# A change to a kernel

A Trainium2 kernel in raw Bass. Each change is traced through the code before it is run; then its result is given, and at the end why.

## The inputs

From the reference program:

~~~python
kernel_name = 'mk_flamingo_gated_d2_seqx_r8_8a2b3d'
~~~

The reference program's inputs, by name, type and shape:

~~~text
x: float32 [16, 64, 256]
ctx_1024: float32 [16, 64, 128]
mask_BxS2_bf1: bool [16, 64]
g_xattn: float32 [2]
g_ffn: float32 [2]
L0_xattn_Wq: float32 [256, 256]
L0_xattn_bq: float32 [256]
L0_xattn_Wk: float32 [128, 256]
L0_xattn_bk: float32 [256]
L0_xattn_Wv: float32 [128, 256]
L0_xattn_bv: float32 [256]
L0_xattn_Wkv_dca: float32 [128, 512]
L0_xattn_bkv_dca: float32 [512]
L0_xattn_qn_w: float32 [16]
L0_xattn_qn_b: float32 [16]
L0_xattn_kn_w: float32 [16]
L0_xattn_kn_b: float32 [16]
L0_xattn_kn_dca_w: float32 [16]
L0_xattn_kn_dca_b: float32 [16]
L0_xattn_Wo: float32 [256, 256]
L0_xattn_bo: float32 [256]
L0_ffn_gate_w: float32 [16, 256]
L0_ffn_Wg: float32 [16, 256, 64]
L0_ffn_Wu: float32 [16, 256, 64]
L0_ffn_Wd: float32 [16, 64, 256]
L0_ffn_sWg: float32 [256, 64]
L0_ffn_sWu: float32 [256, 64]
L0_ffn_sWd: float32 [64, 256]
L0_ffn_shared_gate_w: float32 [256, 1]
L1_xattn_Wq: float32 [256, 2048]
L1_xattn_Wk: float32 [128, 1024]
L1_xattn_Wv: float32 [128, 1024]
L1_xattn_Wo: float32 [2048, 256]
L1_ffn_lut: float32 [16]
L1_ffn_gate_idx: int32 [688, 256]
L1_ffn_up_idx: int32 [688, 256]
L1_ffn_down_idx: int32 [256, 688]
~~~

## The kernel

This version passes the check below. Parts that the changes do not touch are left out, as marked.

~~~python
from contextlib import ExitStack
import numpy as np
import concourse.bass as bass
from concourse import mybir
ALU = mybir.AluOpType
ACT = mybir.ActivationFunctionType
F32 = mybir.dt.float32
F32R = mybir.dt.float32r
BF16 = mybir.dt.bfloat16
I32 = mybir.dt.int32
U32 = mybir.dt.uint32
U8 = mybir.dt.uint8
AX = mybir.AxisListType.X
P = 128
B, S, D = 16, 64, 256
DV = 128
GROUPS = 4
TG = B * S // GROUPS
BG = TG // S
TILES = TG // P
DC = D // P
H0, HD0 = 16, 16
DCA = 16
MAIN = S - DCA
PARTS = ((0, MAIN), (MAIN, S))
PAIRS0 = 4
E, F, TOPK = 16, 64, 4
EC = E * F // P
NL = E + 2
# ... lines 30 to 32 left out
HG = H1 // GROUPS
# ... lines 34 to 41 left out
NVEC = D + D
NVK = 2 * D
NCOL = 6
NWA = 2 * DC * D + 4 * D
NWC = DC * D + 2 * D
GB = 2 * DC * 4 * F + 2 * D
NWS = DC * 2 * F + D + DC * NL
GCW = HG * D + HG // 2 * 2 * DV + HG * D
NCONST = P + 2 + E
NSEL = (EC + 1) * P
LOWER = 32
class Signal:
    def __init__(self, sem, per_group):
        self.sem, self.per_group, self.n, self.base = sem, per_group, 0, 0
# ... lines 56 to 58 left out
    def up(self):
        self.n += 1
        return self.sem, 1
    def at(self, g, n):
        return self.sem, g * self.per_group + (n + self.base)
    def last(self, g):
        return self.sem, self.n + self.base
def build(nc, a):
    ctx = ExitStack()
    with ctx:
        def sb(name, shape, dt=F32):
            return ctx.enter_context(nc.sbuf_tensor(name, shape, dt))[:]
        def sem(name):
            return ctx.enter_context(nc.semaphore(name))
        def signals(phase, **per_group):
            return {k: Signal(sem(f"{phase}_{k}"), n) for k, n in per_group.items()}
        ps = ctx.enter_context(nc.psum_tensor("ps", [P, 8, 512], F32))[:]
# ... lines 76 to 79 left out
        ident, parity = const[:, 0:P], const[:, P:P + 2]
# ... lines 81 to 87 left out
        mask_rows = sb("mask_rows", [P, 2, TG], BF16)
        ones_row = sb("ones_row", [P, P], BF16)
        mask_n8 = sb("mask_n8", [P, GROUPS * TILES], U8)
        mask_n = sb("mask_n", [P, GROUPS * TILES])
# ... lines 92 to 96 left out
        xT_hi = sb("xT_hi", [P, DC, TG], F32R)
        xT_lo = sb("xT_lo", [P, DC, TG], F32R)
        shared_r = sb("shared_r", [P, 2 * NWA], F32R)
        wB_hi = sb("wB_hi", [P, GROUPS * GB], F32R)
        wB_lo = sb("wB_lo", [P, GROUPS * GB], F32R)
# ... lines 102 to 109 stand in the diff
        wN_hi = sb("wN_hi", [P, H1, D], F32R)
        wN_lo = sb("wN_lo", [P, H1, D], F32R)
        work = sb("work", [P, 7800])
        workr = sb("workr", [P, 8 * TG + NSEL], F32R)
# ... lines 114 to 120 left out
        def split_tokens(v):
            return v.rearrange("p c n -> p (c n)")
        def bc_last(v, n):
            return v.unsqueeze(2).broadcast_to([v.shape[0], v.shape[1], n])
        def bc_mid(v, n):
            return v.unsqueeze(1).broadcast_to([v.shape[0], n, v.shape[1]])
# ... lines 127 to 130 left out
        wA_hi, wA_lo = shared_r[:, 0:NWA], shared_r[:, NWA:2 * NWA]
# ... lines 132 to 140 left out
        def wS(w):
# ... lines 142 to 152 left out
        waited = sem("waited")
        const_in, gates_in, x0_in, x_in, ctxT_in, vec_in, lut_in, mask_in = (
            sem(n) for n in ("const_in", "gates_in", "x0_in", "x_in", "ctxT_in", "vec_in", "lut_in", "mask_in"))
        wA1_in, wA2_in, wS_in, sel_in, setup_pool, setup_act, setup_dve, out_done = (
            sem(n) for n in ("wA1_in", "wA2_in", "wS_in", "sel_in", "setup_pool", "setup_act", "setup_dve", "out_done"))
# ... lines 158 to 173 stand in the diff
                     h3=CH, h_hi=CH, h_lo=CH, out_done=1, x_done=TILES, join_done=4, join_hi=4, join_lo=4)
        B_prep_in = sem("B_prep_in")
        C = signals("C", mask_ready=2, ctx_masked=TILES, cx_hi=1, cx_lo=1, q_done=2 * PAIRS1, q_ready=2 * PAIRS1,
                    scores_done=4, maxed=4, shifted=4, exp_ready=4, summed=4, recip_ready=4, probs_ready=4,
                    pT_done=4, pT_hi=4, pT_lo=4, z_done=2 * BG, z_hi=2 * BG, z_lo=2 * BG, out_done=2, x_done=2,
                    bits=4 * 3, level1=8 * 3, chosen=3 * 3, dec_hi=3, dec_lo=3)
        C_nat_in, C_idx_in = sem("C_nat_in"), sem("C_idx_in")
        Dp = signals("D", gu_done=FC, tanh_ready=FC, h1=FC, h3=FC, h_hi=FC, h_lo=FC, out_done=1,
                     x_done=TILES)
        free_at_start = [s.start_at(n) for s, n in ((A["x_done"], 1), (Bp["x_done"], 1), (C["x_done"], 1),
                                                    (Dp["x_done"], 1), (Bp["join_lo"], 1), (Bp["h2"], 3), (Dp["h3"], 3))]
# ... lines 185 to 211 left out
        def front_norm_act(act, f, g):
            act.wait_ge(*A["offset_ready"].at(f - 1, TILES))
            act.wait_ge(*front["xT_done"].at(f, 0))
            for t in range(TILES):
                nc.scalar.activation(xn[:, t, :], x[:, g * TILES + t, :], ACT.Identity, scale=rstd[:, t:t + 1],
                                     bias=offset[:, t:t + 1]).then_inc(*front["xn_ready"].up())
        def turn(src, to):
            for c in range(DC):
                for t in range(TILES):
                    last = nc.tensor.transpose(ps[:, to, c * TG + t * P:c * TG + (t + 1) * P],
                                               src[:, t, c * P:(c + 1) * P], ident)
            return last
        def front_pe(pe, f, to):
            pe.wait_ge(*front["xn_ready"].at(f, TILES))
            turn(xn, to).then_inc(*front["xT_done"].up())
        def front_upper(act, f, to, hi=xT_hi):
            act.wait_ge(*front["xT_done"].at(f, 1))
            nc.scalar.copy(split_tokens(hi), ps[:, to, :]).then_inc(*front["hi_ready"].up())
        def front_lower(dve, f, to, hi=xT_hi, lo=xT_lo):
            dve.wait_ge(*front["hi_ready"].at(f, 1))
            nc.vector.tensor_tensor(split_tokens(lo), ps[:, to, :], split_tokens(hi).bitcast(F32),
                                    ALU.subtract).then_inc(*front["lo_ready"].up())
# ... lines 234 to 238 left out
        def mm3(out, l_hi, l_lo, r_hi, r_lo, start, stop, loose=False):
            for i, (l, r) in enumerate(((l_hi, r_hi), (l_hi, r_lo), (l_lo, r_hi))):
                last = nc.tensor.matmul(out, l, r, start=start and i == 0, stop=stop and i == 2)
            return last
        take = carver(workA)
        qk = take(TILES * 2 * D)
        qk4 = qk.rearrange("p (t k n) -> p t k n", t=TILES, k=2)
        heads = qk.rearrange("p (h n) -> p h n", n=HD0)
# ... lines 247 to 262 stand in the diff
        ctxm = [take_r(TG).rearrange("p (b n) -> p b n", b=BG) for _ in range(4)]
# ... lines 264 to 271 stand in the diff
        def kv_bank(t):
            return ps[:, KV + t, :]
        def pe_A_kv_main(pe, n, t):
# ... lines 275 to 277 left out
            m = [c.rearrange("p b n -> p (b n)")[:, t * P:(t + 1) * P] for c in ctxm]
            mm3(kv_bank(t), m[0], m[1], wkv_hi, wkv_lo, True, False)
        def pe_A_kv_last(pe, t):
# ... lines 281 to 289 stand in the diff
                    tok = slice(t * P, (t + 1) * P)
                    for i, (l, r) in enumerate(((l_hi, r_hi), (l_hi, r_lo), (l_lo, r_hi))):
# ... lines 292 to 306 stand in the diff
                if k:
                    pe.wait_ge(*A["v_ready"].at(n, 2))
                for c in range(DC):
                    for t in range(TILES):
# ... lines 311 to 326 stand in the diff
            for c in range(2):
                o = ps[:, 2 * t + c, :].rearrange("p (k n) -> p k n", n=S)
                for i, (lo, hi) in enumerate(PARTS):
                    first = 16 * i + 8 * c
                    last = nc.tensor.matmul(o[:, :, lo:hi], ident_A, bc_last(neg_maxA[:, t, first:first + 8], hi - lo),
                                            start=False, stop=True, skip_group_check=True)
            last.then_inc(*A["shifted"].up())
        def act_A_ctx(act, n):
            for i, (lo, hi) in enumerate(PARTS):
                nc.scalar.copy(ctxm[2 * i][:, :, lo:hi], ctx_rows(n, lo, hi)).then_inc(*A["ctx_hi"].up())
        def act_A_square_k(act, n):
# ... lines 338 to 347 stand in the diff
            nc.scalar.activation(sq4[:, :, 0, :], ps[:, Q_BANK, :].rearrange("p (t n) -> p t n", t=TILES),
                                 ACT.Square).then_inc(*A["squared"].up())
        def act_A_guess(act, n):
            act.wait_ge(*A["grp_var"].at(n, 1))
            nc.scalar.activation(gln, gvar, ACT.Ln).then_inc(*A["act"].up())
            act.wait_ge(*A["act"].at(n, 1))
            nc.scalar.activation(guess, gln, ACT.Exp, scale=-0.5).then_inc(*A["grp_guess"].up())
        def act_A_qk(act, n):
            act.wait_ge(*A["qT_done"].at(n, 1))
            for h in range(2):
                nc.scalar.activation(qx[:, :, h, :], ps[:, QT, :].rearrange("p (k n) -> p k n", n=S), ACT.Identity,
                                     scale=q_scale[:, h:h + 1], bias=q_shift[:, h:h + 1]
                                     ).then_inc(*A["qx_ready"].up())
        def dve_A_ctx(dve, n):
            for i, (lo, hi) in enumerate(PARTS):
                dve.wait_ge(*A["ctx_hi"].at(n, i + 1))
                nc.vector.tensor_tensor(ctxm[2 * i + 1][:, :, lo:hi], ctx_rows(n, lo, hi),
                                        ctxm[2 * i][:, :, lo:hi].bitcast(F32), ALU.subtract
                                        ).then_inc(*A["ctx_lo"].up())
        def dve_A_var(dve, n):
# ... lines 368 to 371 left out
            nc.vector.tensor_scalar(gvar, gssq, 1.0 / HD0, 1e-6, ALU.mult, ALU.add).then_inc(*A["grp_var"].up())
        def dve_A_scale(dve, n):
            dve.wait_ge(*A["grp_guess"].at(n, 1))
            nc.vector.tensor_tensor(gsq, guess, guess, ALU.mult).then_inc(*A["dve"].up())
            dve.wait_ge(*A["dve"].at(n, 2))
            nc.vector.scalar_tensor_tensor(out=gfix, in0=gsq, scalar=-0.5, in1=gvar, op0=ALU.mult,
                                           op1=ALU.mult).then_inc(*A["dve"].up())
            dve.wait_ge(*A["dve"].at(n, 3))
            nc.vector.scalar_tensor_tensor(out=grs, in0=gfix, scalar=1.5, in1=guess, op0=ALU.add,
                                           op1=ALU.mult).then_inc(*A["dve"].up())
# ... lines 382 to 409 stand in the diff
            for k in range(8):
# ... lines 411 to 432 stand in the diff
                                 scale=HD0 ** -0.5).then_inc(*A["exp_ready"].up())
        def act_A_probs(act, g, t):
# ... lines 435 to 456 stand in the diff
                                        ALU.max, negate=True).then_inc(*A["maxed"].up())
        def dve_A_sum(dve, g, t):
            dve.wait_ge(*A["exp_ready"].at(g, t + 1))
            for i, (lo, hi) in enumerate(PARTS):
                nc.vector.tensor_reduce(smA[:, t, 16 * i:16 * i + 16], probs[:, t, :, lo:hi], AX,
                                        ALU.add).then_inc(*A["summed"].up())
            dve.wait_ge(*A["summed"].at(g, 2 * t + 2))
            nc.vector.reciprocal(rcA[:, t, :], smA[:, t, :]).then_inc(*A["recip_ready"].up())
            dve.wait_ge(*A["recip_ready"].at(g, t + 1))
            v = probs[:, t, :, MAIN:S]
# ... lines 467 to 473 stand in the diff
            xg = x[:, g * TILES:(g + 1) * TILES, :]
            nc.vector.scalar_tensor_tensor(out=xg, in0=ps[:, OUT_A, :].rearrange("p (t n) -> p t n", t=TILES),
                                           scalar=tg[:, 0:1], in1=xg, op0=ALU.mult,
                                           op1=ALU.add).then_inc(*A["x_done"].up())
        def pool_A_scale(pool, g, t):
            pool.wait_ge(*A["recip_ready"].at(g, t + 1))
            v = probs[:, t, :, 0:MAIN]
            nc.gpsimd.tensor_tensor(v, v, bc_last(rcA[:, t, 0:16], MAIN), ALU.mult).then_inc(*A["probs_ready"].up())
        def pool_A_prep(pool, g, half):
            pool.wait_ge(*A["prep_hi"].at(g, 1))
            r = slice(half * GB // 2, (half + 1) * GB // 2)
            nc.gpsimd.tensor_tensor(wB_lo[:, bass.ds(g * GB, GB)][:, r], stage[:, r],
                                    wB_hi[:, bass.ds(g * GB, GB)][:, r].bitcast(F32), ALU.subtract
                                    ).then_inc(*A["prep_lo"].up())
        def keep_warm(n, bank):
            for _ in range(n):
                nc.tensor.matmul(ps[:, bank, :], shared_r[:, 0:P], shared_r[:, 0:512], start=True, stop=True)
        def pe_A_start(pe):
# ... lines 492 to 536 stand in the diff
                pe_A_out(pe, g - 1)
            if more:
                pe.wait_ge(*front["lo_ready"].at(g + 2, 1))
# ... lines 540 to 605 stand in the diff
            def centre(v, first, n):
                h, mean = v.rearrange("p (h n) -> p h n", n=HD0), gsum[:, 0:n]
                nc.vector.tensor_reduce(mean, h, AX, ALU.add).then_inc(centred, 1)
                dve.wait_ge(centred, first + 1)
                nc.vector.tensor_scalar(mean, mean, 1.0 / HD0, None, ALU.mult).then_inc(centred, 1)
                dve.wait_ge(centred, first + 2)
                nc.vector.tensor_tensor(h, h, bc_last(mean, HD0), ALU.subtract).then_inc(centred, 1)
                dve.wait_ge(centred, first + 3)
            dve.wait_ge(wA1_in, 16)
# ... lines 615 to 638 stand in the diff
            dve.wait_ge(lut_in, 16)
# ... lines 640 to 666 stand in the diff
                dve_A_scale(dve, n)
            if g:
                dve_A_add(dve, g - 1)
            if more:
                dve_A_k(dve, n)
            if n + 1 < GROUPS:
                if g:
# ... lines 674 to 684 stand in the diff
            if g:
                pool_A_prep(pool, g, 0)
            pool_A_scale(pool, g, 0)
# ... lines 688 to 691 left out
        def sp_A(sp, g):
            sp.dma_start(stage[:, 0:GB], a["wB"][bass.ds(g, 1)].rearrange("o p n -> p (o n)")).then_inc(A_prep_in, 16)
# ... lines 694 to 697 left out
        take = carver(work)
# ... lines 699 to 706 left out
        take_r = carver(workr)
# ... lines 708 to 710 left out
        sel = take_r((EC + 1) * P).rearrange("p (k n) -> p k n", k=EC + 1)
# ... lines 712 to 717 left out
        JOIN = ((wM_hi, wM_lo), (wM_hi, wM_lo), (wN_hi, wN_lo), (wN_hi, wN_lo))
# ... lines 719 to 809 left out
        def act_B(act, g):
            def tanh(k):
                act.wait_ge(*Bp["gu_done"].at(g, k + 1))
                n = rows_B(k)
                nc.scalar.activation(th[k % 3][0:n], gate_of(k)[0:n], ACT.Tanh,
                                     scale=0.5).then_inc(*Bp["tanh_ready"].up())
# ... lines 816 to 842 left out
        def dve_B(dve, g):
# ... lines 844 to 858 left out
            def join(r):
                dve.wait_ge(*Bp["join_hi"].at(g, r + 1))
                hi, lo = (w[:, bass.ds(g * HG + 2 * (r % 2), 2), :] for w in JOIN[r])
# ... lines 862 to 933 left out
        take = carver(work)
# ... lines 935 to 939 left out
        take_r = carver(workr)
# ... lines 941 to 1173 left out
        def dve_C(dve, g, more):
# ... lines 1175 to 1178 left out
                nc.vector.tensor_reduce(neg_max[:, n, :], sc, AX, ALU.max, negate=True).then_inc(*C["maxed"].up())
# ... lines 1180 to 1182 left out
                nc.vector.tensor_reduce(smC[:, n, :], pC[:, s], AX, ALU.add).then_inc(*C["summed"].up())
                dve.wait_ge(*C["summed"].at(g, n + 1))
                nc.vector.reciprocal(rcC[:, n, :], smC[:, n, :]).then_inc(*C["recip_ready"].up())
            def lower_probs(u):
                for s in range(2):
                    dve.wait_ge(*C["pT_hi"].at(g, 2 * u + s + 1))
                    lo, hi = (v.rearrange("p t (j n) -> p t j n", j=PAIRS1)[:, :, 2 * s:2 * s + 2, :]
# ... lines 1190 to 1198 left out
            def add(u):
# ... lines 1200 to 1268 left out
        def pool_C(pool, g):
            def scale(u):
# ... lines 1271 to 1318 left out
        take = carver(work)
        fth, fh1, fh3 = ([take(TG) for _ in range(3)] for _ in range(3))
        take_r = carver(workr)
# ... lines 1322 to 1327 left out
        def pe_D_gate_up(pe, g, k):
            hi, lo = xT_D(g)
# ... lines 1330 to 1363 left out
        def act_D_tanh(act, g, k):
            n = rows_D(k)
            act.wait_ge(*Dp["gu_done"].at(g, k + 1))
            nc.scalar.activation(fth[k % 3][0:n], gate_of(k)[0:n], ACT.Tanh,
                                 scale=0.5).then_inc(*Dp["tanh_ready"].up())
# ... lines 1369 to 1421 left out
        def sp_D(sp, g):
            sp.wait_ge(*Dp["x_done"].at(g, TILES))
# ... lines 1424 to 1427 left out
        def _(sp):
            xr = a["x"].rearrange("t p n -> p t n")
            sp.dma_start(stage[:, 0:NWC], a["wA"][:, 0:NWC]).then_inc(wA1_in, 16)
            sp.dma_start(x[:, 0:TILES, :], xr[:, 0:TILES, :]).then_inc(x0_in, 16)
            sp.dma_start(stage[:, NWC:NWA], a["wA"][:, NWC:NWA]).then_inc(wA2_in, 16)
# ... lines 1433 to 1453 stand in the diff
            for g in range(GROUPS):
                sp_B(sp, g)
            sp_C_start(sp)
# ... lines 1457 to 1463 left out
        def _(pe):
            pe.wait_ge(const_in, 16)
            pe_A_start(pe)
            for g in range(GROUPS):
                pe_A(pe, g, g + 1 < GROUPS)
# ... lines 1469 to 1475 stand in the diff
            pe.wait_ge(*Bp["x_done"].at(GROUPS, 0))
            pe.wait_ge(ident_ready, 1)
            pe_C_start(pe)
# ... lines 1479 to 1481 left out
            for g in range(GROUPS):
                pe_D(pe, g, g + 1 < GROUPS)
        @block.scalar
# ... lines 1485 to 1495 stand in the diff
            act_A_start(act)
            for g in range(GROUPS):
                act_A(act, g, g + 1 < GROUPS)
            act_A_upper(act, GROUPS - 1)
            act.wait_ge(*A["x_done"].at(GROUPS, 0))
            for g in range(GROUPS):
                act_B(act, g)
            act.wait_ge(setup_dve, 6)
            act.wait_ge(*Bp["x_done"].at(GROUPS, 0))
            nc.scalar.copy(ident_r, ident).then_inc(ident_ready, 1)
# ... lines 1506 to 1512 left out
        def _(dve):
# ... lines 1514 to 1526 left out
            for w in pad:
                nc.vector.memset(w, 0.0).then_inc(setup_dve, 1)
            dve.wait_ge(mask_cleared, 1)
# ... lines 1530 to 1535 left out
                dve_D(dve, g, g + 1 < GROUPS)
        @block.gpsimd
# ... lines 1538 to 1547 stand in the diff
            pool.wait_ge(*A["x_done"].at(GROUPS, 0))
            for g in range(GROUPS):
                pool_B(pool, g)
            pool.wait_ge(setup_dve, 6)
            pool.wait_ge(*Bp["x_done"].at(GROUPS, 0))
# ... lines 1553 to 1560 left out
def laid_out(i):
# ... lines 1562 to 1574 left out
    bkv = by_head(np.concatenate([i["L0_xattn_bk"], i["L0_xattn_bv"]]))
    f["vec_main"], f["vec_last"] = bkv, i["L0_xattn_bkv_dca"]
    f["cols"] = np.stack([np.tile(i[f"L0_xattn_{n}"], P // HD0)
# ... lines 1578 to 1594 left out
    up = [i[n].T.reshape(DC, P, GROUPS, IG).transpose(2, 1, 0, 3).reshape(GROUPS, P, -1)
          for n in ("L1_ffn_gate_idx", "L1_ffn_up_idx")]
# ... lines 1597 to 1609 left out
    sel = np.zeros((E + 1, EC + 1, P), np.float32)
# ... lines 1611 to 1627 left out
~~~

## The check

Each version is built for the chip and then run in the instruction-level simulator with its race detector on. The run must end, and the outputs must be finite and agree with the reference within bounds. A version can fail by a data race, a semaphore race, a deadlock, NaN or inf, wrong values, a read of memory that it has not written, or a refusal by the build. The simulator fills memory that was never written with NaN and refuses most reads of bytes that still belong to an earlier tile.

## Change 1, to the kernel above

~~~diff
--- before.py
+++ after.py
@@ -102,8 +102,8 @@
         wS_hi = sb("wS_hi", [P, NWS], F32R)
         wS_lo = sb("wS_lo", [P, NWS], F32R)
         stage = sb("stage", [P, GCW])
-        with nc.sbuf_tensor("workA", [P, 13762], F32) as early, \
-                nc.sbuf_tensor("workAr", [P, 4 * TG + 2 * DC * TG + TILES * 32 + P + 2 * (NVEC + NVK)], F32R) as early_r:
+        with nc.sbuf_tensor("workA", [P, 11714], F32) as early, \
+                nc.sbuf_tensor("workAr", [P, 4 * TG + 2 * DC * TG + TILES * 32 + 2 * P + NVEC + NVK], F32R) as early_r:
             workA, workAr = early[:], early_r[:]
         wM_hi = sb("wM_hi", [P, H1, D], F32R)
         wM_lo = sb("wM_lo", [P, H1, D], F32R)
@@ -158,16 +158,17 @@
         ident_ready, mask_cleared = sem("ident_ready"), sem("mask_cleared")
         front = signals("front", stat=4, var_ready=1, rstd_ready=1, xn_ready=2, xT_done=1, hi_ready=1, lo_ready=1)
         A = signals("A", dve=4, act=1, ctx_hi=2, ctx_lo=2, kv_done=2, q_done=1, v_ready=2, offset_ready=TILES,
-                    squared=2, grp_var=1, grp_guess=1, scaled=2, qT_done=2, kT_ready=2 * PAIRS0,
-                    qx_ready=2, scores_done=2, maxed=4, shifted=2, exp_ready=2, summed=4, recip_ready=2,
-                    probs_ready=2, last_ready=2, pT_done=2, pT_ready=2, pv_done=1, an_ready=4, anT_done=1, an_hi=1, an_lo=1,
+                    squared=2, grp_var=1, grp_guess=1, scaled=2, qT_done=2, kT_ready=2,
+                    qx_ready=2, scores_done=1, maxed=4, shifted=2, exp_ready=2, summed=4, recip_ready=2,
+                    probs_ready=2, last_ready=2, pT_done=2, pT_ready=2, pv_done=1, an_hi=1, an_lo=1,
                     o_done=1, x_done=1, prep_hi=1, prep_lo=2)
         centred, wA_hi_ready, wA_lo_ready = sem("centred"), sem("wA_hi_ready"), sem("wA_lo_ready")
         A_prep_in = sem("A_prep_in")
         ident_A_ready, tg_ready = sem("ident_A_ready"), sem("tg_ready")
         bias_hi_ready, bias_lo_ready = sem("bias_hi_ready"), sem("bias_lo_ready")
-        ctxT0_in, x1_in = sem("ctxT0_in"), sem("x1_in")
-        padded = sem("padded")
+        ctxT0_in, x1_in, cols_in = sem("ctxT0_in"), sem("x1_in"), sem("cols_in")
+        padded, sel_ready, vec2_in = sem("padded"), sem("sel_ready"), sem("vec2_in")
+        wv_hi_ready, wv_lo_ready = sem("wv_hi_ready"), sem("wv_lo_ready")
         CH = EC + 1
         Bp = signals("B", dve=12, logits_done=1, shifted=1, exp_ready=1, gate_ready=1, comb_ready=2,
                      combT_done=1, combT_hi=1, combT_lo=1, gu_done=CH, tanh_ready=CH, h1=CH, h2=CH, bc_done=CH,
@@ -247,16 +248,15 @@
         sq = take(TILES * 2 * D)
         probs = take(TILES * 1024).rearrange("p (t k n) -> p t k n", t=TILES, n=S)
         pT = take(TILES * 1024).rearrange("p (t k n) -> p t k n", t=TILES, n=P)
-        vz2 = [take(TILES * 8 * 2 * 32).rearrange("p (t k b n) -> p t k b n", t=TILES, k=8, b=2) for _ in range(2)]
+        v2 = [take(TILES * 8 * 2 * 32).rearrange("p (t k h n) -> p t k h n", t=TILES, k=8, h=2) for _ in range(2)]
         bias = take(NVEC + NVK)
-        vec, veck = bias[:, 0:NVEC], bias[:, NVEC:]
-        bq, bkv = vec[:, 0:D], veck
+        b_q, b_out = slice(0, D), slice(3 * D, 4 * D)
+        b_kv = slice(D, 3 * D)
         offset = take(TILES)
         cols = take(NCOL)
         q_scale, q_shift = take(2), take(2)
-        kx = take(DC * BG * PAIRS0 * S).rearrange("p (k a n) -> p k a n", a=PAIRS0, n=S)
+        kT = take(DC * BG * S).rearrange("p (k n) -> p k n", n=S)
         qx = take(2 * DC * TG).rearrange("p (k h n) -> p k h n", h=2, n=S)
-        an = take(TILES * D).rearrange("p (t n) -> p t n", t=TILES)
         gsum, gssq, gvar, gln, guess, gsq, gfix, grs = (take(64) for _ in range(8))
         smA, rcA = (take(64).rearrange("p (t n) -> p t n", t=TILES) for _ in range(2))
         take_r = carver(workAr)
@@ -264,8 +264,9 @@
         aT_hi, aT_lo = (take_r(DC * TG).rearrange("p (c n) -> p c n", c=DC) for _ in range(2))
         neg_maxA = take_r(TILES * 32).rearrange("p (t n) -> p t n", t=TILES)
         ident_A = take_r(P)
-        bias_hi, bias_lo = take_r(NVEC + NVK), take_r(NVEC + NVK)
-        FRONT_A, KV, Q_BANK, QT, KT, VALUES, TURN_OUT, OUT_A = 3, 4, 6, 6, 4, 5, 6, 7
+        bias_r, bias_sel = take_r(NVEC + NVK), take_r(P)
+        FRONT_A, KV, Q_BANK, QT, KT, VALUES, OUT_A = 3, 4, 6, 6, 4, 5, 7
+        wS_in_raw, sel_raw = work[:, 0:NWS], work[0:E + 1, NWS:NWS + NSEL]
         sq4 = sq.rearrange("p (t k n) -> p t k n", t=TILES, k=2)
         def ctx_rows(g, lo, hi):
             return ctx_T[:, bass.ds(g * TG, TG)].rearrange("p (b n) -> p b n", b=BG)[:, :, lo:hi]
@@ -281,9 +282,8 @@
             m = [c.rearrange("p b n -> p (b n)")[:, t * P:(t + 1) * P] for c in ctxm]
             mm3(kv_bank(t), m[2], m[3], wkvd_hi, wkvd_lo, False, False)
         def pe_A_kv_bias(pe, t):
-            for b in (bias_hi, bias_lo):
-                last = nc.tensor.matmul(kv_bank(t), ident_A, b[:, NVEC:], start=False, stop=b is bias_lo)
-            last.then_inc(*A["kv_done"].up())
+            nc.tensor.matmul(kv_bank(t), bias_sel, bias_r[:, b_kv], start=False, stop=True
+                             ).then_inc(*A["kv_done"].up())
         def rows_by_weights(to, l_hi, l_lo, r_hi, r_lo):
             for t in range(TILES):
                 for c in range(DC):
@@ -292,15 +292,14 @@
                         nc.tensor.matmul(ps[:, to, t * D:(t + 1) * D], l[:, c, tok], r[:, c, :],
                                          start=t == 0 and c == 0 and i == 0, stop=False, skip_group_check=True)
         def rows_bias(to, cols_of):
-            for b in (bias_hi, bias_lo):
-                last = nc.tensor.matmul(ps[:, to, :].rearrange("p (t n) -> p t n", t=TILES), ident_A,
-                                        bc_mid(b[:, cols_of], TILES), start=False, stop=True, skip_group_check=True)
-            return last
+            return nc.tensor.matmul(ps[:, to, :].rearrange("p (t n) -> p t n", t=TILES), bias_sel,
+                                    bc_mid(bias_r[:, cols_of], TILES), start=False, stop=True,
+                                    skip_group_check=True)
         def pe_A_q_main(pe, n):
             x_split(pe, n)
             rows_by_weights(Q_BANK, xT_hi, xT_lo, wq_hi, wq_lo)
         def pe_A_q_bias(pe):
-            rows_bias(Q_BANK, slice(0, D)).then_inc(*A["q_done"].up())
+            rows_bias(Q_BANK, b_q).then_inc(*A["q_done"].up())
         def pe_A_turn(pe, n):
             for k, to in enumerate((QT, KT)):
                 pe.wait_ge(*A["scaled"].at(n, k + 1))
@@ -311,16 +310,16 @@
                         last = nc.tensor.transpose(ps[:, to, c * TG + t * P:c * TG + (t + 1) * P],
                                                    qk4[:, t, k, c * P:(c + 1) * P], ident)
                 last.then_inc(*A["qT_done"].up())
-        def pe_A_scores(pe, n, t):
-            pe.wait_ge(*A["kT_ready"].at(n, 2 * PAIRS0))
+        def pe_A_scores(pe, n):
+            pe.wait_ge(*A["kT_ready"].at(n, 2))
             pe.wait_ge(*A["qx_ready"].at(n, 2))
             for c in range(DC):
-                o = ps[:, 2 * t + c, :].rearrange("p (a b n) -> p a b n", a=PAIRS0, b=2)
-                for b in range(2):
-                    k = c * BG + 2 * t + b
-                    last = nc.tensor.matmul(o[:, :, b, :], qx[:, k].rearrange("p h n -> p (h n)"),
-                                            kx[:, k], start=b == 0, stop=False,
-                                            skip_group_check=True)
+                for b in range(BG):
+                    k = c * BG + b
+                    for p in range(PAIRS0):
+                        r = slice(32 * p, 32 * p + 32)
+                        last = nc.tensor.matmul(ps[:, p, k * S:(k + 1) * S], qx[r, k].rearrange("p h n -> p (h n)"),
+                                                kT[r, k], start=k == 0, stop=False, skip_group_check=True)
             last.then_inc(*A["scores_done"].up())
         def pe_A_shift(pe, g, t):
             pe.wait_ge(*A["maxed"].at(g, 2 * t + 2))
@@ -338,10 +337,9 @@
             act.wait_ge(*A["kv_done"].at(n, 2))
             nc.scalar.activation(sq4[:, :, 1, :], ps[:, KV:KV + 2, 0:D], ACT.Square).then_inc(*A["squared"].up())
         def act_A_v(act, n):
-            for b in range(2):
-                r = slice(S * b, S * b + S)
-                nc.scalar.copy(vz2[n % 2][r, :, :, b, :],
-                               ps[r, KV:KV + 2, D:2 * D].rearrange("p t (k n) -> p t k n", n=32)
+            for h in range(2):
+                nc.scalar.copy(v2[n % 2][:, :, :, h, h * HD0:(h + 1) * HD0],
+                               ps[:, KV:KV + 2, D:2 * D].rearrange("p t (k h n) -> p t k h n", h=2, n=HD0)[:, :, :, h, :]
                                ).then_inc(*A["v_ready"].up())
         def act_A_square_q(act, n):
             act.wait_ge(*A["q_done"].at(n, 1))
@@ -382,28 +380,18 @@
             dve.wait_ge(*A["dve"].at(n, 4))
             r = grs.rearrange("p (t k h) -> p t k h", t=TILES, k=2)
             for k, v in enumerate((ps[:, Q_BANK, :].rearrange("p (t n) -> p t n", t=TILES), ps[:, KV:KV + 2, 0:D])):
+                if k:
+                    dve.wait_ge(*A["v_ready"].at(n, 2))
                 nc.vector.tensor_tensor(qk4[:, :, k, :].rearrange("p t (h n) -> p t h n", n=HD0),
                                         v.rearrange("p t (h n) -> p t h n", n=HD0),
                                         r[:, :, k, :].unsqueeze(3).broadcast_to([P, TILES, H0, HD0]),
                                         ALU.mult).then_inc(*A["scaled"].up())
-        def act_A_k(act, n):
-            act.wait_ge(*A["qT_done"].at(n, 2))
-            p = PAIRS0 - 1
-            for i, (lo, hi) in enumerate(PARTS):
-                r = slice(32 * p, 32 * p + 32)
-                nc.scalar.activation(kx[r, :, p, lo:hi],
-                                     ps[r, KT, :].rearrange("p (k n) -> p k n", n=S)[:, :, lo:hi], ACT.Identity,
-                                     scale=cols[r, 2 + 2 * i:3 + 2 * i], bias=cols[r, 3 + 2 * i:4 + 2 * i]
-                                     ).then_inc(*A["kT_ready"].up())
         def dve_A_k(dve, n):
             dve.wait_ge(*A["qT_done"].at(n, 2))
-            for p in range(PAIRS0 - 1):
-                for i, (lo, hi) in enumerate(PARTS):
-                    r = slice(32 * p, 32 * p + 32)
-                    nc.vector.tensor_scalar(kx[r, :, p, lo:hi],
-                                            ps[r, KT, :].rearrange("p (k n) -> p k n", n=S)[:, :, lo:hi],
-                                            cols[r, 2 + 2 * i:3 + 2 * i], cols[r, 3 + 2 * i:4 + 2 * i],
-                                            ALU.mult, ALU.add).then_inc(*A["kT_ready"].up())
+            for i, (lo, hi) in enumerate(PARTS):
+                nc.vector.tensor_scalar(kT[:, :, lo:hi], ps[:, KT, :].rearrange("p (k n) -> p k n", n=S)[:, :, lo:hi],
+                                        cols[:, 2 + 2 * i:3 + 2 * i], cols[:, 3 + 2 * i:4 + 2 * i],
+                                        ALU.mult, ALU.add).then_inc(*A["kT_ready"].up())
         def pe_A_probs(pe, g, t):
             pe.wait_ge(*A["probs_ready"].at(g, t + 1))
             pe.wait_ge(*A["last_ready"].at(g, t + 1))
@@ -411,22 +399,25 @@
                 last = nc.tensor.transpose(ps[:, 2 * t + k // 4, k % 4 * P:(k % 4 + 1) * P],
                                            probs[:, t, 2 * k:2 * k + 2, :].rearrange("p a b -> p (a b)"), ident)
             last.then_inc(*A["pT_done"].up())
-        def pe_A_values(pe, g, t):
-            pe.wait_ge(*A["pT_ready"].at(g, t + 1))
+        def pe_A_values(pe, g):
+            pe.wait_ge(*A["pT_ready"].at(g, TILES))
             pe.wait_ge(*A["v_ready"].at(g, 2))
-            for k in range(8):
-                last = nc.tensor.matmul(ps[:, VALUES + 2 * t, k * 64:(k + 1) * 64], pT[:, t, k, :],
-                                        vz2[g % 2][:, t, k].rearrange("p b n -> p (b n)"), start=True, stop=True)
-            if t == TILES - 1:
-                last.then_inc(*A["pv_done"].up())
-        def pe_A_turn_out(pe, g):
-            pe.wait_ge(*A["an_ready"].at(g, 4))
-            turn(an, TURN_OUT).then_inc(*A["anT_done"].up())
+            pe.wait_ge(*A["x_done"].at(g, 0))
+            for i in range(DC * TILES):
+                for h in range(2):
+                    for p in range(PAIRS0):
+                        for b in range(2):
+                            r = slice(S * b, S * b + S)
+                            last = nc.tensor.matmul(ps[32 * p:32 * p + 32, VALUES + 2 * b, i * S:(i + 1) * S],
+                                                    v2[g % 2][r, i % TILES, i // TILES * PAIRS0 + p, h],
+                                                    pT[r, p // 2, p % 2 * 4 + i, h * S:(h + 1) * S],
+                                                    start=i == 0 and h == 0, stop=h == 1, skip_group_check=True)
+            last.then_inc(*A["pv_done"].up())
         def pe_A_out(pe, g):
             pe.wait_ge(*A["an_hi"].at(g, 1))
             pe.wait_ge(*A["an_lo"].at(g, 1))
             rows_by_weights(OUT_A, aT_hi, aT_lo, wo_hi, wo_lo)
-            rows_bias(OUT_A, slice(D, 2 * D)).then_inc(*A["o_done"].up())
+            rows_bias(OUT_A, b_out).then_inc(*A["o_done"].up())
         def act_A_exp(act, g, t):
             act.wait_ge(*A["shifted"].at(g, t + 1))
             nc.scalar.activation(split_tokens(probs[:, t]), split_tokens(ps[:, 2 * t:2 * t + 2, :]), ACT.Exp,
@@ -435,22 +426,18 @@
             act.wait_ge(*A["pT_done"].at(g, t + 1))
             nc.scalar.copy(split_tokens(pT[:, t]), split_tokens(ps[:, 2 * t:2 * t + 2, :])
                            ).then_inc(*A["pT_ready"].up())
-        def act_A_an(act, g):
+        def attended():
+            return ps[:, VALUES:VALUES + 3:2, 0:DC * P].rearrange("p b (i n) -> p b i n", n=S)
+        def by_batch(v):
+            return split_tokens(v).rearrange("p (i b n) -> p b i n", b=2, n=S)
+        def act_A_upper(act, g):
             act.wait_ge(*A["pv_done"].at(g, 1))
-            for b in range(2):
-                for h in range(2):
-                    src = ps[S * h:S * h + S, VALUES:VALUES + 3:2, :].rearrange("p t (k b h n) -> p t k b h n",
-                                                                               b=2, h=2, n=HD0)
-                    dst = an[S * b:S * b + S].rearrange("p t (k h n) -> p t k h n", k=8, h=2)
-                    nc.scalar.copy(dst[:, :, :, h, :], src[:, :, :, b, h, :]).then_inc(*A["an_ready"].up())
-        def act_A_upper(act, g):
-            act.wait_ge(*A["anT_done"].at(g, 1))
-            nc.scalar.copy(split_tokens(aT_hi), ps[:, TURN_OUT, :]).then_inc(*A["an_hi"].up())
+            nc.scalar.copy(by_batch(aT_hi), attended()).then_inc(*A["an_hi"].up())
         def act_A_prep(act, g):
             act.wait_ge(A_prep_in, g * 16 + 16)
             nc.scalar.copy(wB_hi[:, bass.ds(g * GB, GB)], stage[:, 0:GB]).then_inc(*A["prep_hi"].up())
         def dve_A_top(dve, g, t):
-            dve.wait_ge(*A["scores_done"].at(g, t + 1))
+            dve.wait_ge(*A["scores_done"].at(g, 1))
             s = split_tokens(ps[:, 2 * t:2 * t + 2, :]).rearrange("p (k n) -> p k n", n=S)
             for i, (lo, hi) in enumerate(PARTS):
                 nc.vector.tensor_reduce(neg_maxA[:, t, 16 * i:16 * i + 16], s[:, :, lo:hi], AX,
@@ -467,7 +454,7 @@
             nc.vector.tensor_tensor(v, v, bc_last(rcA[:, t, 16:32], DCA), ALU.mult).then_inc(*A["last_ready"].up())
         def dve_A_lower(dve, g):
             dve.wait_ge(*A["an_hi"].at(g, 1))
-            nc.vector.tensor_tensor(split_tokens(aT_lo), ps[:, TURN_OUT, :], split_tokens(aT_hi).bitcast(F32),
+            nc.vector.tensor_tensor(by_batch(aT_lo), attended(), by_batch(aT_hi).bitcast(F32),
                                     ALU.subtract).then_inc(*A["an_lo"].up())
         def dve_A_add(dve, g):
             dve.wait_ge(*A["o_done"].at(g, 1))
@@ -492,45 +479,39 @@
             pe.wait_ge(wA_hi_ready, 1)
             keep_warm(8, 0)
             front_pe(pe, 0, FRONT_A)
-            pe.wait_ge(wA_lo_ready, 2)
+            pe.wait_ge(wA_lo_ready, 1)
+            pe.wait_ge(wv_lo_ready, 1)
             for t in range(TILES):
                 pe_A_kv_main(pe, 0, t)
                 pe_A_kv_last(pe, t)
             pe_A_q_main(pe, 0)
-            pe.wait_ge(ident_A_ready, 1)
-            pe.wait_ge(bias_hi_ready, 1)
             pe.wait_ge(bias_lo_ready, 1)
-            pe_A_q_bias(pe)
             for t in range(TILES):
                 pe_A_kv_bias(pe, t)
-            keep_warm(5, 0)
-            front_pe(pe, 1, FRONT_A)
+            pe_A_q_bias(pe)
+            keep_warm(10, 0)
+            front_pe(pe, 1, OUT_A)
+            keep_warm(4, 0)
+            pe_A_turn(pe, 0)
             keep_warm(6, 0)
-            pe_A_turn(pe, 0)
-            keep_warm(8, 0)
-            pe_A_scores(pe, 0, 0)
-            pe.wait_ge(*front["lo_ready"].at(1, 1))
-            pe_A_scores(pe, 0, 1)
+            pe_A_scores(pe, 0)
+            pe.wait_ge(wA_lo_ready, 2)
         def pe_A(pe, g, more):
             n = g + 1
             if more:
                 pe_A_kv_main(pe, n, 0)
+            pe_A_shift(pe, g, 0)
+            if more:
+                pe.wait_ge(*A["an_lo"].at(g, 0))
                 pe_A_kv_last(pe, 0)
                 pe_A_kv_bias(pe, 0)
-            pe_A_shift(pe, g, 0)
-            if g:
-                pe_A_turn_out(pe, g - 1)
-            if more:
+            pe_A_shift(pe, g, 1)
+            if more:
+                pe_A_q_main(pe, n)
+                pe_A_q_bias(pe)
                 pe_A_kv_main(pe, n, 1)
-            pe_A_shift(pe, g, 1)
-            if more:
                 pe_A_kv_last(pe, 1)
                 pe_A_kv_bias(pe, 1)
-            if g:
-                pe.wait_ge(*A["an_lo"].at(g - 1, 1))
-            if more:
-                pe_A_q_main(pe, n)
-                pe_A_q_bias(pe)
                 front_pe(pe, g + 2, FRONT_A)
             pe_A_probs(pe, g, 0)
             if g:
@@ -540,66 +521,56 @@
             pe_A_probs(pe, g, 1)
             if more:
                 pe_A_turn(pe, n)
-            pe_A_values(pe, g, 0)
-            pe.wait_ge(*A["x_done"].at(g, 0))
-            pe_A_values(pe, g, 1)
-            if more:
-                keep_warm(5, 0)
-                pe_A_scores(pe, n, 0)
-                pe_A_scores(pe, n, 1)
+            pe_A_values(pe, g)
+            if more:
+                pe_A_scores(pe, n)
         def pe_A_end(pe):
-            keep_warm(6, 0)
-            pe_A_turn_out(pe, GROUPS - 1)
-            keep_warm(5, 0)
+            keep_warm(8, 0)
             pe_A_out(pe, GROUPS - 1)
             keep_warm(9, 0)
         def act_A_start(act):
-            act_A_ctx(act, 0)
             nc.scalar.copy(ident_A, ident).then_inc(ident_A_ready, 1)
-            act.wait_ge(centred, 9)
-            nc.scalar.copy(bias_hi, bias).then_inc(bias_hi_ready, 1)
+            for half in range(2):
+                r = slice(half * S, half * S + S)
+                nc.scalar.copy(bias_sel[r].rearrange("p (b n) -> p b n", b=2), bc_mid(ident[r, r], 2)
+                               ).then_inc(ident_A_ready, 1)
+            act.wait_ge(wA2_in, 16)
+            nc.scalar.copy(wA_hi[:, NWC + 2 * D:], stage[:, NWC + 2 * D:NWA]).then_inc(wA_hi_ready, 1)
             front_upper(act, 0, FRONT_A)
+            act.wait_ge(centred, 6)
+            nc.scalar.copy(bias_r, bias).then_inc(bias_hi_ready, 1)
+            act_A_square_k(act, 0)
             act_A_square_q(act, 0)
-            act_A_square_k(act, 0)
+            act_A_guess(act, 0)
+            act_A_v(act, 0)
             front_norm_act(act, 1, 1)
-            act_A_v(act, 0)
-            act_A_guess(act, 0)
-            front_upper(act, 1, FRONT_A)
+            act_A_qk(act, 0)
+            front_upper(act, 1, OUT_A)
             act.wait_ge(ctxT_in, 16)
             act_A_ctx(act, 1)
-            act_A_qk(act, 0)
-            act_A_k(act, 0)
             act.wait_ge(wS_in, 16)
-            nc.scalar.copy(wS_hi, stage[:, GB:GB + NWS]).then_inc(setup_act, 1)
-            act.wait_ge(sel_in, 16)
-            act.wait_ge(padded, 2)
-            for r in (0, LOWER):
-                nc.scalar.copy(sel[r:r + E + 1].rearrange("p k n -> p (k n)"), stage[0:E + 1, 0:NSEL]
-                               ).then_inc(setup_act, 1)
+            nc.scalar.copy(wS_hi, wS_in_raw).then_inc(setup_act, 1)
+            act_A_prep(act, 0)
         def act_A(act, g, more):
             n = g + 1
-            act_A_exp(act, g, 0)
             if g:
                 act_A_upper(act, g - 1)
+            act_A_exp(act, g, 0)
             act_A_exp(act, g, 1)
-            if g == 0:
-                act_A_prep(act, 0)
             if more:
                 front_norm_act(act, g + 2, (g + 2) % GROUPS)
+                act_A_square_q(act, n)
                 act_A_square_k(act, n)
-                act_A_v(act, n)
-                act_A_square_q(act, n)
                 front_upper(act, g + 2, FRONT_A)
             act_A_probs(act, g, 0)
             if more:
                 act_A_guess(act, n)
+                act_A_v(act, n)
             act_A_probs(act, g, 1)
             if more:
                 act_A_qk(act, n)
-                act_A_k(act, n)
             if n + 1 < GROUPS:
                 act_A_ctx(act, n + 1)
-            act_A_an(act, g)
             if more:
                 act_A_prep(act, n)
         def dve_A_start(dve):
@@ -615,24 +586,27 @@
             centre(stage[:, 0:NWC], 0, NWC // HD0)
             dve.wait_ge(x0_in, 16)
             front_dve(dve, 0, 0)
+            dve.wait_ge(ctxT0_in, 16)
+            dve.wait_ge(setup_pool, 4)
+            dve_A_ctx(dve, 0)
             dve.wait_ge(wA_hi_ready, 1)
             nc.vector.tensor_tensor(wA_lo[:, 0:NWC], stage[:, 0:NWC], wA_hi[:, 0:NWC].bitcast(F32),
                                     ALU.subtract).then_inc(wA_lo_ready, 1)
-            dve.wait_ge(wA_hi_ready, 2)
-            nc.vector.tensor_tensor(wA_lo[:, NWC:], stage[:, NWC:NWA], wA_hi[:, NWC:].bitcast(F32),
-                                    ALU.subtract).then_inc(wA_lo_ready, 1)
-            dve.wait_ge(ctxT0_in, 16)
-            dve.wait_ge(setup_pool, 5)
-            dve_A_ctx(dve, 0)
-            dve.wait_ge(vec_in, 16 * 6)
-            centre(bq, 3, H0)
-            centre(bkv[:, 0:D], 6, H0)
+            dve.wait_ge(wv_hi_ready, 1)
+            r = slice(NWC, NWC + 2 * D)
+            nc.vector.tensor_tensor(wA_lo[:, r], stage[:, r], wA_hi[:, r].bitcast(F32),
+                                    ALU.subtract).then_inc(wv_lo_ready, 1)
             front_lower(dve, 0, FRONT_A)
+            dve.wait_ge(vec_in, 16 * 5)
+            dve.wait_ge(vec2_in, 16)
+            centre(bias[:, 0:2 * D], 3, 2 * H0)
             dve.wait_ge(bias_hi_ready, 1)
-            nc.vector.tensor_tensor(bias_lo, bias, bias_hi.bitcast(F32), ALU.subtract).then_inc(bias_lo_ready, 1)
+            nc.vector.tensor_tensor(bias_r[S:P], bias[S:P], bias_r[S:P].bitcast(F32),
+                                    ALU.subtract).then_inc(bias_lo_ready, 1)
             dve.wait_ge(x1_in, 16)
             front_stats(dve, 1, 1)
             dve.wait_ge(const_in, 16)
+            dve.wait_ge(cols_in, 16)
             nc.vector.tensor_scalar(q_scale, parity, cols[:, 0:1], None, ALU.mult).then_inc(setup_dve, 1)
             nc.vector.tensor_scalar(q_shift, parity, cols[:, 1:2], None, ALU.mult).then_inc(setup_dve, 1)
             dve_A_var(dve, 0)
@@ -640,27 +614,23 @@
             lp = lut.rearrange("p (j b) -> p j b", b=2)
             nc.vector.tensor_tensor(lut_step, lp[:, :, 1], lp[:, :, 0], ALU.subtract).then_inc(setup_dve, 1)
             dve_A_scale(dve, 0)
-            front_lower(dve, 1, FRONT_A)
+            dve.wait_ge(wA_hi_ready, 2)
+            r = slice(NWC + 2 * D, NWA)
+            nc.vector.tensor_tensor(wA_lo[:, r], stage[:, r], wA_hi[:, r].bitcast(F32),
+                                    ALU.subtract).then_inc(wA_lo_ready, 1)
             dve_A_k(dve, 0)
+            front_lower(dve, 1, OUT_A)
             dve.wait_ge(x_in, 16)
             front_stats(dve, 2, 2)
             dve_A_ctx(dve, 1)
-            dve.wait_ge(mask_in, 32)
-            nc.vector.tensor_copy(mask_n, mask_n8).then_inc(setup_dve, 1)
-            nc.vector.memset(ones_row, 1.0).then_inc(setup_dve, 1)
-            nc.vector.memset(mask_rows, 0.0).then_inc(mask_cleared, 1)
         def dve_A(dve, g, more):
             n = g + 1
             dve_A_top(dve, g, 0)
             dve_A_top(dve, g, 1)
-            dve_A_sum(dve, g, 0)
             if g:
                 dve_A_lower(dve, g - 1)
+            dve_A_sum(dve, g, 0)
             dve_A_sum(dve, g, 1)
-            if g == 0:
-                dve.wait_ge(setup_act, 1)
-                nc.vector.tensor_tensor(wS_lo, stage[:, GB:GB + NWS], wS_hi.bitcast(F32),
-                                        ALU.subtract).then_inc(setup_dve, 1)
             if more:
                 dve_A_var(dve, n)
                 front_lower(dve, g + 2, FRONT_A)
@@ -674,11 +644,22 @@
                     dve.wait_ge(*A["x_done"].at(g, 0))
                 front_stats(dve, g + 3, (g + 3) % GROUPS)
                 dve_A_ctx(dve, n + 1)
+            if n + 1 == GROUPS:
+                dve.wait_ge(setup_act, 1)
+                nc.vector.tensor_tensor(wS_lo, wS_in_raw, wS_hi.bitcast(F32), ALU.subtract).then_inc(setup_dve, 1)
+                dve.wait_ge(mask_in, 32)
+                nc.vector.tensor_copy(mask_n, mask_n8).then_inc(setup_dve, 1)
+                nc.vector.memset(ones_row, 1.0).then_inc(setup_dve, 1)
+                nc.vector.memset(mask_rows, 0.0).then_inc(mask_cleared, 1)
         def pool_A_start(pool):
             front_pool(pool, 0)
             front_pool_offset(pool, 1)
             nc.gpsimd.memset(comb_rows.bitcast(F32), 0.0).then_inc(padded, 1)
             nc.gpsimd.memset(sel.rearrange("p k n -> p (k n)").bitcast(F32), 0.0).then_inc(padded, 1)
+            pool.wait_ge(sel_in, 16)
+            pool.wait_ge(padded, 2)
+            for r in (0, LOWER):
+                nc.gpsimd.tensor_copy(sel[r:r + E + 1].rearrange("p k n -> p (k n)"), sel_raw).then_inc(sel_ready, 1)
         def pool_A(pool, g, more):
             if more:
                 front_pool_offset(pool, g + 2)
@@ -1433,21 +1414,24 @@
             sp.dma_start(const, a["const"]).then_inc(const_in, 16)
             sp.dma_start(gates, a["gates"].partition_broadcast(P)).then_inc(gates_in, 16)
             sp.dma_start(ctx_T[:, 0:TG], a["ctx_T"][:, 0:TG]).then_inc(ctxT0_in, 16)
-            sp.dma_start(vec, a["vec"].partition_broadcast(P)).then_inc(vec_in, 16)
+            for to, v in ((b_q, slice(0, D)), (b_out, slice(D, 2 * D))):
+                sp.dma_start(bias[:, to], a["vec"][v].partition_broadcast(P)
+                             ).then_inc(vec2_in if to is b_out else vec_in, 16)
             for b in range(2):
                 for (lo, hi), v in zip(PARTS, (a["vec_main"], a["vec_last"])):
-                    sp.dma_start(veck[b * S + lo:b * S + hi, :], v.partition_broadcast(hi - lo)).then_inc(vec_in, 16)
-            sp.dma_start(cols, a["cols"]).then_inc(vec_in, 16)
+                    sp.dma_start(bias[b * S + lo:b * S + hi, b_kv], v.partition_broadcast(hi - lo)
+                                 ).then_inc(vec_in, 16)
+            sp.dma_start(cols, a["cols"]).then_inc(cols_in, 16)
             sp.dma_start(x[:, TILES:2 * TILES, :], xr[:, TILES:2 * TILES, :]).then_inc(x1_in, 16)
             sp.dma_start(ctx_T[:, TG:], a["ctx_T"][:, TG:]).then_inc(ctxT_in, 16)
             sp.dma_start(x[:, 2 * TILES:, :], xr[:, 2 * TILES:, :]).then_inc(x_in, 16)
             sp.dma_start(lut, a["lut"].partition_broadcast(P)).then_inc(lut_in, 16)
             sp.dma_start(mask_row8, a["mask_row"]).then_inc(mask_in, 16)
             sp.dma_start(mask_n8, a["mask_n"]).then_inc(mask_in, 16)
+            sp.dma_start(wS_in_raw, a["wS"]).then_inc(wS_in, 16)
+            sp.dma_start(sel_raw, a["sel"]).then_inc(sel_in, 16)
             sp.wait_ge(wA_lo_ready, 2)
-            sp.dma_start(stage[:, GB:GB + NWS], a["wS"]).then_inc(wS_in, 16)
-            sp.dma_start(stage[0:E + 1, 0:NSEL], a["sel"]).then_inc(sel_in, 16)
-            sp.wait_ge(setup_act, 3)
+            sp.wait_ge(wv_lo_ready, 1)
             for g in range(GROUPS):
                 sp_A(sp, g)
             sp.wait_ge(setup_dve, 6)
@@ -1469,7 +1453,8 @@
             pe_A_end(pe)
             pe.wait_ge(*A["prep_lo"].at(GROUPS, 0))
             pe.wait_ge(setup_dve, 6)
-            pe.wait_ge(setup_act, 3)
+            pe.wait_ge(setup_act, 1)
+            pe.wait_ge(sel_ready, 2)
             pe.wait_ge(*A["x_done"].at(GROUPS, 0))
             for g in range(GROUPS):
                 pe_B(pe, g)
@@ -1485,11 +1470,13 @@
         def _(act):
             act.wait_ge(centred, 3)
             nc.scalar.copy(wA_hi[:, 0:NWC], stage[:, 0:NWC]).then_inc(wA_hi_ready, 1)
+            act.wait_ge(ctxT0_in, 16)
+            act.wait_ge(setup_pool, 4)
+            act_A_ctx(act, 0)
             act.wait_ge(wA2_in, 16)
-            nc.scalar.copy(wA_hi[:, NWC:], stage[:, NWC:NWA]).then_inc(wA_hi_ready, 1)
-            act.wait_ge(ctxT0_in, 16)
+            r = slice(NWC, NWC + 2 * D)
+            nc.scalar.copy(wA_hi[:, r], stage[:, r]).then_inc(wv_hi_ready, 1)
             act.wait_ge(const_in, 16)
-            act.wait_ge(setup_pool, 5)
             act.wait_ge(gates_in, 16)
             nc.scalar.activation(tg, gates, ACT.Tanh).then_inc(tg_ready, 1)
             nc.scalar.preload_act_table_set("natural_log_exp_and_others")
@@ -1538,10 +1525,9 @@
         def _(pool):
             nc.gpsimd.memset(expo, -0.5).then_inc(setup_pool, 1)
             nc.gpsimd.memset(workAr[:, 0:4 * TG].bitcast(F32), 0.0).then_inc(setup_pool, 1)
-            nc.gpsimd.memset(kx.rearrange("p k a n -> p (k a n)"), 0.0).then_inc(setup_pool, 1)
-            for vz in vz2:
-                nc.gpsimd.memset(vz.rearrange("p t k b n -> p (t k b n)"), 0.0).then_inc(setup_pool, 1)
-            pool.wait_ge(setup_pool, 5)
+            for v in v2:
+                nc.gpsimd.memset(v.rearrange("p t k h n -> p (t k h n)"), 0.0).then_inc(setup_pool, 1)
+            pool.wait_ge(setup_pool, 4)
             pool_A_start(pool)
             for g in range(GROUPS):
                 pool_A(pool, g, g + 1 < GROUPS)
~~~

### Trace

1. Hunks in order.
- `workA` 13762→11714; `workAr` resized.
- Counts `kT_ready=2`, `scores_done=1`; new `cols_in`, `sel_ready`, `vec2_in`, `wv_hi_ready`, `wv_lo_ready`.
- `v2`, `kT`, `b_q/b_kv/b_out` replace `vz2`, `kx`, `vec/veck`; `an` goes.
- `bias_r`, `bias_sel`; `wS_in_raw`, `sel_raw` in `work`.
- Bias matmuls use `bias_sel`.
- `pe_A_scores`: 32-row tiles into bank `p`.
- `act_A_v` writes `v2` by `h`; `dve_A_scale` gains a `v_ready` wait; `act_A_k` goes.
- `pe_A_values`: 64-row tiles into banks 5, 7; `attended()` feeds `aT_hi/aT_lo`.
- Start and loop orders of PE, ACT and DVE change, and Pool's start.
- DMAs, final waits, `setup_pool` 5→4.

2. Sizes. TG=256, BG=4, TILES=2, DC=2, NWC=1024, NWA=2048. `kx` 2048 becomes `kT` 512 and `an` 512 goes: 2048 less, equal to 13762−11714. `workAr` old tail P+2·1024=2176, new 2P+1024=1280; takes are `ident_A` 128, `bias_r` 1024, `bias_sel` 128 = 1280. `work`: NWS=256+256+36=548, NSEL=9·128=1152, sum 1700 < 7800.

3. Semaphore counts. `setup_pool`: expo, workAr, two `v2` = 4. `vec_in`: `b_q` plus four `b_kv` DMAs = 80 = `16 * 5`. `centred`: 3 + 3 = 6. `setup_act` 1, `sel_ready` 2, `wA_lo_ready` 2, `wA_hi_ready` 2. `setup_dve`: q_scale, q_shift, lut_step, wS_lo, mask_n, ones_row = 6; the last three run at `n + 1 == GROUPS`, g=2. `setup_pool, 4` and `vec_in, 80` are full counts; each other semaphore counted in this step has one incrementing engine.

4. Bias arithmetic. `bias_sel[p, b*64+j] = ident[p, half*64+j]`, so column m has ones at partitions m%64 and m%64+64. DVE rewrites `bias_r[S:P]` as bias − hi; partitions 0..63 hold hi. The product gives hi[m%64]+lo[m%64]. The rows `b*S+lo:b*S+hi` repeat for both halves, so the sum is right. `centre(bias[:, 0:2*D])` covers bq and the K half, as the two old calls did.

5. Who orders `bias_sel` before PE? `pe.wait_ge(ident_A_ready, 1)` is removed. ACT writes `bias_sel`, later `bias_r` with `.then_inc(bias_hi_ready, 1)`; DVE waits on it and raises `bias_lo_ready`; PE waits on that. The Trainium skill, "PSUM — Partial Sum Buffer", states the ScalarE queue is strict FIFO and that an engine-attached increment fires on completion; the chain rests on that. `ident_A` rides the same chain.

6. Scores. k = 0..7, 8·64 = 512 columns in bank p; M=128 (h, token), N=64. Each row tile has its own bank, which meets the row-tile rule in the same skill page. `start=k == 0` clears the bank bits; k=1..7 overwrite their own columns; the shift matmul accumulates on set bits. Bank 2t+c now means pair p=2t+c, and max, shift, exp, sum act per 64-column block alike. Partition group p of chunk c holds heads c·8+2p, +1, selected by `parity` in `qx`.

7. Values. In `probs[:, t]`, block index = c'·8+k with p=2t+c'. Transpose k' takes blocks 2k', 2k'+1: c'=k'//4, and with i=k'%4 the old k = 2i+b, so chunk i//2, batch 2(i%2)+b, tile i%2. `pT[r, p // 2, p % 2 * 4 + i, h*S:...]` matches, rows (b, key). `v2[r, i % TILES, i // TILES * 4 + p, h]` holds head h's 16 columns, zeros elsewhere from the Pool memset. Output partition (h, d) in quadrant p; h=0 overwrites, h=1 adds. `start=i == 0 and h == 0` fires once per bank×quadrant. `by_batch`: flat index i·128+b·64+n = c·256+t·128+b·64+n. Indices agree. Row tiles b=0, 1 write banks 5, 7 apart.

8. Bank 3 is both FRONT_A and score bank p=3. Start: front 0 in bank 3 is read by `front_lower(dve, 0)`, before `bias_lo_ready`. Front 1 moves to bank 7, so the removed `lo_ready.at(1, 1)` before scores is not needed for bank 3. In the loop `front_pe(g+2, FRONT_A)` waits on `xn_ready`, raised by ACT after `act_A_exp(g, 1)` read banks 2, 3. `pe_A_probs(g, 1)` follows `lo_ready.at(g + 2, 1)`. `pe_A_scores(n)` follows `pT_ready.at(g, TILES)` in `pe_A_values`, covering all four banks.

9. Bank 7. Front 1 is read by `front_upper/lower(1, OUT_A)`; `pe_A_q_main(1)` calls `x_split`, whose lines are left out; `last_ready` from DVE, issued after `front_lower(1)`, precedes `pe_A_values(0)`. Values g: `x_done.at(g, 0)` covers `dve_A_add(g-1)`. `pe_A_out(g-1)` waits on `an_hi`, `an_lo` before overwriting bank 7.

10. Bank 5 is VALUES and KV+1. `pe_A_values(g)` follows `pe_A_turn(n)`, which waits on `scaled` 2 and `v_ready.at(n, 2)`. Next trip `pe_A_kv_main(n, 1)` follows `an_lo.at(g, 0)` = g, raised by `dve_A_lower(g-1)`. For g=0 the value is 0 and readers of group 0 were passed by `pe_A_turn(0)`. Is there a cycle? DVE: top(g,0), top(g,1), lower(g-1) needs `an_hi`, ACT's first act in `act_A`, needing only `pv_done(g-1)`. Free.

11. ACT against DVE on banks 4, 5. `act_A_v` now follows the guess; DVE's k=1 read waits `v_ready.at(n, 2)`. k=0 reads bank 6, whose ACT reader `square_q` precedes the guess. `act_A_v(n)` sits after `act_A_probs(g, 0)`, which needs `pT_done`, needing DVE sum(g,0), earlier than `dve_A_scale`. `lo_ready(g+2)` comes before `dve_A_scale`. No cycle. Bank 6: `q_main(n)` follows scores(g), which waited `qx_ready`. Bank 4: `kv_main(n, 0)` follows `kT_ready`.

12. `v2[n%2]` rewrite: values(g-1) read it; ACT waited `pv_done(g-1)`. `aT_hi` rewrite in upper(g): `pv_done(g)` comes after `pe_A_out(g-1)` in matmul order. `kT`, `qx` rewrites wait `qT_done(n)`, after scores(g).

13. `ctxm`. `act_A_ctx(n+1)` follows `qT_done(n)`, after the kv matmuls of n; start likewise after `act_A_qk(0)`. `act_A_ctx(0)` waits `ctxT0_in` and `setup_pool, 4`.

14. Weights. First part covers wq, wk (centred), `NWC:NWC+2D` the V weights, the rest wo; the slicing lines are left out. PE waits `wv_lo_ready` before kv and `wA_lo_ready, 2` before any out. `keep_warm` reads `shared_r[:, 0:512]`, inside part one. SP overwrites `stage` after `wA_lo_ready, 2` and `wv_lo_ready`. `act_A_prep(0)` then cannot stall DVE's second lo, which needs only `wA_hi_ready, 2`.

15. `cols`: DVE waits `cols_in`; ACT uses `q_scale` after `qT_done`, downstream of DVE. `ident` in `act_A_start` follows `const_in`. `work`: raw readers raise `setup_dve`, `setup_act`, `sel_ready`; PE waits on all before phase B, Pool copied earlier in its own order, SP waits `setup_dve, 6`. Whether a phase-B DMA lands in `work[548:1700]` is left out; Pool's copy precedes `prep_lo`. Pool's `sel` copy waits `padded, 2`, SBUF to SBUF at partitions 0 and 32.

16. Weighing. No certain fault was found. The riskiest new access is `pe_A_kv_main(pe, n, 1)` over bank 5 while `attended()` is read, closed by `pe.wait_ge(*A["an_lo"].at(g, 0))`; next is `bias_sel`, closed by `bias_lo_ready`. Remaining risk lies in left-out lines and a possible race there. The version is forecast to pass.

Verdict before the run: it passes the check (chance of passing: 77 in 100).

### Result

The version failed with a data race.

~~~text
RaceCondition: Serialization hazard (Pool instruction with Q7 core 0 writing SBUF partitions 32-47 then Pool instruction with Q7 core 2 writing SBUF partitions 32-47): the earlier instruction is Pool instruction #17 and engine Pool is only synchronized with Pool instructions through #15 when the current instruction issues; two Q7 cores both reading, or both writing, the same 16 SBUF partitions at the same time can corrupt data and hang the Pool engine (seen on trn2 hardware). Make the Pool engine wait for the earlier instruction's completion before it issues the current one.
Earlier instruction:
I-6008 :  PL TensorCopy out=[dt.float32r@workr_set+104192:[[3200, 17], [1, 1152]]] in=[dt.float32@work_set+548:[[7800, 17], [1, 1152]]]  update:S[sel_ready]++1
Current instruction:
I-6010 :  PL TensorTensor wait:S[front_var_ready]>=3 out=[dt.float32@rstd_set:[[2, 128], [1, 2]]] in=[dt.float32@ve_set:[[2, 128], [1, 2]], dt.float32@expo_set:[[2, 128], [1, 2]]] op=AluOpType.pow  update:S[front_rstd_ready]++1
~~~

## Trying a fix

The message pairs two Pool instructions without a completion wait between them. The earlier, #17, is `tensor_copy` into `sel` at `r = LOWER`: 17 partitions from 32, so Q7 core 0, counted from the operand's start, writes 32-47. The current one is the 128-partition `pow` into `rstd`, reached by `front_pool_offset(pool, 2)` in `pool_A(0)`, where core 2 owns 32-47. Its `front_var_ready` wait concerns DVE; Pool is synchronized through #15 only, likely the `sel` memset covered by `padded`. The change moved these copies from ACT to Pool and gave Pool no wait on `sel_ready`. Count 2 must be awaited before Pool's next instruction. The end of `pool_A_start` covers whatever follows. The two copies themselves keep core 0 on 0-15 and 32-47, so they need no wait between them.

~~~diff
--- before.py
+++ after.py
@@ -661,4 +661,5 @@
             for r in (0, LOWER):
                 nc.gpsimd.tensor_copy(sel[r:r + E + 1].rearrange("p k n -> p (k n)"), sel_raw).then_inc(sel_ready, 1)
+            pool.wait_ge(sel_ready, 2)
         def pool_A(pool, g, more):
             if more:
~~~

Each copy raises `sel_ready` by 1 and nothing else raises it, so count 2 means both have completed before `pow` issues. The copies depend only on `sel_in` and `padded`, so the new wait closes no cycle, and no later increment can disturb it. Space is unchanged. The remaining risk is a second fault hidden by this early stop, in the reordered loop or the reuse of `work`; the recounted bank and semaphore orders hold. Chance of passing: 80 in 100.

The patched version passed the check.

The run confirms that waiting for both copies removes the race and that the copies need no wait between them; the patched version was not run on a chip. The patch cures the fault and keeps the whole change. It gives up the overlap of the copies with Pool's next instruction. That `pow` is "reached by `front_pool_offset(pool, 2)`" and that its wait "concerns DVE" rest on left-out lines and are only likely.

## Why change 1 failed

The deciding rule comes from the message: two Q7 cores must not both write, or both read, the same 16 partitions at the same time. Here both write, and that the tensors differ does not help. The Trainium skill, "GPSIMD Engine Reference", states that consecutive Pool instructions are no barrier between the cores. Before the change the copies ran on ScalarE, which has no Q7 cores. The message reports corruption and a hang of Pool as seen on trn2.

The trace in hindsight. Step 15 reached the line and closed it with "Pool's `sel` copy waits `padded, 2`, SBUF to SBUF at partitions 0 and 32." That checks legality and the memset before the copy. It did not look at the next Pool instruction.

The printed code showed the shift and the missing wait: `sel_raw` sits at `work[0:E + 1, ...]`, one destination starts at `LOWER = 32`, and the only printed wait on `sel_ready` is PE's. `pool_A` follows with no wait on the copies.

In the same step, "Pool copied earlier in its own order" takes issue order for completion, against the GPSIMD page's warning. Step 16 ranked bank 5 as the riskiest access and left this copy out. Step 3's list for `setup_dve` leaves out the printed `pad` memsets, which also raise it. With the one wait added, the patched version passed, so the check found no second fault behind this one.

To carry over. When a change puts a compute instruction on GpSimd, count the Q7 cores from the start partition of each operand, and do the same for the Pool instructions that follow. Where a different core reads, or writes, the same 16 partitions as the earlier one did, check that Pool has waited for the earlier instruction's completion, even if the two touch other bytes. Where the same core serves those partitions in both, this rule asks for no wait.
